# A change to a kernel

A Trainium2 kernel in Tile. Each change is traced through the code before it is run; then its result is given, and at the end why.

## The inputs

From the reference program:

~~~python
kernel_name = 'mk_adj_resnorm_d2_adj_64_78966a'
def setup_inputs(seed: int = 0):
    np.random.seed(seed)
    _w = jnp.asarray
    def _rec_inputs():
        import jax
        import jax.numpy as jnp
        _gk = jax.random.key(seed)
        x = -0.0005207 + 1.001 * jax.random.normal(jax.random.fold_in(_gk, 1), (16, 1024, 64), jnp.float32)
        _a = jax.random.bernoulli(jax.random.fold_in(_gk, 2), 0.00390625, (16, 1024, 1024))
        _a = jnp.logical_or(_a, jnp.swapaxes(_a, -1, -2))
        _a = jnp.logical_or(_a, jnp.eye(1024, dtype=bool))
        adj = _a.astype(jnp.int32)
        return x, adj
    x, adj = _rec_inputs()
    def _L0_gnn_setup():
        import jax, jax.numpy as jnp
        import numpy as np
        B, M, D, H, NBT = (256, 128, 64, 8, 5)
        NEG_SLOPE = 0.2
        key = jax.random.key(seed)
        ks = jax.random.split(key, 10)
        s = 1.0 / np.sqrt(D)
        sp = 1.0 / np.sqrt(D * H)
        return {'atom_embeddings': jax.random.normal(ks[0], (B, M, D), dtype=jnp.float32), 'edges': jax.random.randint(ks[1], (B, M, M), 0, NBT, dtype=jnp.int32), 'Wq': jax.random.normal(ks[2], (D, D * H), dtype=jnp.float32) * s, 'bq': jnp.zeros((D * H,), dtype=jnp.float32), 'Wk': jax.random.normal(ks[3], (D, D * H), dtype=jnp.float32) * s, 'bk': jnp.zeros((D * H,), dtype=jnp.float32), 'Wv': jax.random.normal(ks[4], (D, D * H), dtype=jnp.float32) * s, 'bv': jnp.zeros((D * H,), dtype=jnp.float32), 'edge_bias': jax.random.normal(ks[5], (NBT, H), dtype=jnp.float32) * 0.1, 'Wp': jax.random.normal(ks[6], (D * H, D), dtype=jnp.float32) * sp, 'bp': jnp.zeros((D,), dtype=jnp.float32)}
    _L0_gnn_all = _L0_gnn_setup()
    _L0_gnn_in = {k: v for k, v in _L0_gnn_all.items() if k in ('Wq', 'bq', 'Wk', 'bk', 'Wv', 'bv', 'edge_bias', 'Wp', 'bp', )}
    del _L0_gnn_all
    def _L1_gnn_setup():
        import jax, jax.numpy as jnp
        import numpy as np
        ALPHA = 0.2
        NEG_INF = -9000000000000000.0
        key = jax.random.key(seed)
        ks = jax.random.split(key, 6)
        B, N, F_IN, F_OUT = (4, 1024, 64, 64)
        h = jax.random.normal(ks[0], (B, N, F_IN), dtype=jnp.float32)
        adj = jax.random.randint(ks[1], (B, N, N), 0, 2, dtype=jnp.int32)
        lin_w = jax.random.normal(ks[2], (F_OUT, F_IN), dtype=jnp.float32) * (1.0 / np.sqrt(F_IN))
        lin_b = jax.random.normal(ks[3], (F_OUT,), dtype=jnp.float32) * 0.02
        W_w = jax.random.normal(ks[4], (F_OUT, 2 * F_OUT), dtype=jnp.float32) * (1.0 / np.sqrt(2 * F_OUT))
        a = jax.random.normal(ks[5], (F_OUT, 1), dtype=jnp.float32) * (1.414 / np.sqrt(F_OUT))
        return {'h': h, 'adj': adj, 'lin_w': lin_w, 'lin_b': lin_b, 'W_w': W_w, 'a': a}
    _L1_gnn_all = _L1_gnn_setup()
    _L1_gnn_in = {k: v for k, v in _L1_gnn_all.items() if k in ('lin_w', 'lin_b', 'W_w', 'a', )}
    del _L1_gnn_all
    return {
        "x": x,
        "adj": adj,
        "L0_gnn_Wq": _L0_gnn_in["Wq"],
        "L0_gnn_bq": _L0_gnn_in["bq"],
        "L0_gnn_Wk": _L0_gnn_in["Wk"],
        "L0_gnn_bk": _L0_gnn_in["bk"],
        "L0_gnn_Wv": _L0_gnn_in["Wv"],
        "L0_gnn_bv": _L0_gnn_in["bv"],
        "L0_gnn_edge_bias": _L0_gnn_in["edge_bias"],
        "L0_gnn_Wp": _L0_gnn_in["Wp"],
        "L0_gnn_bp": _L0_gnn_in["bp"],
        "L1_gnn_lin_w": _L1_gnn_in["lin_w"],
        "L1_gnn_lin_b": _L1_gnn_in["lin_b"],
        "L1_gnn_W_w": _L1_gnn_in["W_w"],
        "L1_gnn_a": _L1_gnn_in["a"],
    }
~~~

## The kernel

This version passes the check below. Parts that the changes do not touch are left out, as marked.

~~~python
from contextlib import ExitStack
import concourse.bass as bass
import concourse.tile as tile
from concourse import mybir
from concourse.bass import ds, ts
from concourse.masks import make_identity
from concourse._compat import with_exitstack
F32 = mybir.dt.float32
I32 = mybir.dt.int32
AF = mybir.ActivationFunctionType
ALU = mybir.AluOpType
NEG = -(2.0**100)
SLOPE = 0.2
EPS = 1e-5
GR = 8
SEG = 256
WIN = 34
# ... lines 18 to 27 left out
):
    nc = tc.nc
    B, N, D = x.shape
    H = edge_bias.shape[1]
    HD = H * D
    P = 128
    NT = N // P
# ... lines 35 to 38 left out
    cst = ctx.enter_context(tc.tile_pool(name="cst", bufs=1))
    dram = ctx.enter_context(tc.tile_pool(name="dram", bufs=2, space=bass.MemoryType.DRAM))
    fast = ExitStack()
    fst = fast.enter_context(tc.tile_pool(name="fst", bufs=1))
# ... lines 43 to 45 left out
    ident = cst.tile([P, P], F32, name="ident")
# ... lines 47 to 51 left out
    def sub(n):
        return slice(n * D, n * D + D)
# ... lines 54 to 59 left out
    def halves(name, cols_):
        t = fst.tile([P] + cols_, F32, tag=name, name=name)
        nc.gpsimd.memset(t, 0.0)
        return t
# ... lines 64 to 66 left out
    def head_T(w, name):
        t = tmp.tile([P, NC, D], F32, tag=name, name=name)
        for c in range(NC):
            pw = bank(f"{name}_{c}")
            nc.tensor.transpose(pw[:, 0, 0:D], w[:, ts(c, P)], ident[0:D, 0:D])
            nc.vector.tensor_copy(t[:, c, :], pw[:, 0, 0:D])
        return t
    wqT, wkT, wvT = (head_T(w, n) for w, n in ((wq_l, "wqT"), (wk_l, "wkT"), (wv_l, "wvT")))
    def columns(b, name):
        t = tmp.tile([P, NC], F32, tag=name, name=name)
        nc.sync.dma_start(t, b.rearrange("(c p) -> p c", p=P))
        return t
# ... lines 79 to 85 stand in the diff
    for h in range(H):
        c, r = h // 2, sub(h % 2)
        pw = bank(f"h_{h}")
        pc = bank(f"hc_{h}")
        for n in range(2):
            o = sub(n)
            nc.tensor.matmul(pw[o, 0, 0:D], wqT[r, c, :], wkT[r, c, :], start=True, stop=True)
            nc.tensor.matmul(pw[o, 1, 0:D], wvT[r, c, :], wp_l[r, c, :], start=True, stop=True)
# ... lines 94 to 100 stand in the diff
        nc.vector.tensor_scalar(qb[:, h : h + 1], pw[:, 2, 0:1], QS1, None, ALU.mult)
        nc.tensor.matmul(pc[0:1, 0, 0:1], bq_c[r, c : c + 1], bk_c[r, c : c + 1], start=True, stop=True)
        nc.vector.tensor_scalar(wc1[:, h : h + 1], pc[0:1, 0, 0:1], QS1, None, ALU.mult)
    eb1 = tmp.tile([1, H], F32, name="eb1")
    nc.sync.dma_start(eb1, edge_bias[1:2, :])
    nc.vector.tensor_tensor(wc1, wc1, eb1, ALU.add)
    wc_row = tmp.tile([1, 2, H, GR], F32, name="wc_row")
    for n in range(2):
        nc.vector.tensor_copy(wc_row[:, n, :, :], wc1.unsqueeze(2).to_broadcast([1, H, GR]))
    wcb = fst.tile([P, 1], F32, name="wcb")
    pw = bank("wcb")
    nc.tensor.matmul(
        pw[:, 0, 0:1], wc_row.rearrange("o n h i -> o (n h i)"), ones[0:1, 0:1], start=True, stop=True
# ... lines 114 to 119 stand in the diff
        nc.sync.dma_start(bp_c[sub(n), :], bp.unsqueeze(1))
        for c in range(NC):
# ... lines 122 to 128 stand in the diff
    nc.sync.dma_start(lb_c, lin_b.unsqueeze(1))
    pw = bank("ww")
    for n in range(2):
        nc.tensor.transpose(pw[0:D, n, 0:D], ww_l[:, ts(n, D)], ident[0:D, 0:D])
    wwT = tmp.tile([D, 2, D], F32, name="wwT")
    nc.vector.tensor_copy(wwT, pw[0:D, 0:2, 0:D])
    lin2 = halves("lin2", [2, D])
    w1h = halves("w1h", [2, D])
    w2d = fst.tile([P, D], F32, name="w2d")
    pw = bank("lin")
# ... lines 139 to 147 left out
    pw = bank("ub")
    nc.tensor.matmul(pw[0:1, 0, 0:D], lb_c, w12b, start=True, stop=True)
    ub_r = tmp.tile([1, 2, D], F32, name="ub_r")
    nc.vector.tensor_copy(ub_r[:, 0, :], pw[0:1, 0, 0:D])
    nc.sync.dma_start(ub_r[:, 1, :], lin_b.unsqueeze(0))
    rows_b = fst.tile([P, 2, D], F32, name="rows_b")
    pw = bank("rows_b")
# ... lines 155 to 168 stand in the diff
    one_i = tmp.tile([P, 1], I32, name="one_i")
    nc.vector.memset(one_i, 1)
    code_i = tmp.tile([P, 1], I32, name="code_i")
    nc.vector.tensor_scalar(ri, ri, GR - 1, None, ALU.bitwise_and)
    nc.vector.tensor_tensor(code_i, one_i, ri, ALU.logical_shift_left)
    nc.vector.tensor_scalar(code_i, code_i, LAST - 1, None, ALU.bitwise_and)
    code = fst.tile([P, 1], F32, name="code")
# ... lines 176 to 189 left out
    in_q = fst.tile([P, NQ], F32, name="in_q")
# ... lines 191 to 194 left out
    rep_q = fst.tile([P, NQ, H, GR], BF16, name="rep_q")
# ... lines 196 to 199 left out
    ident_b = fst.tile([P, P], BF16, name="ident_b")
# ... lines 201 to 207 left out
    bad = cst.tile([P, 1], F32, name="bad")
    nc.vector.memset(bad, 0.0)
    setup.close()
    CORNERS = ((0, 0), (1, 1), (0, 1), (1, 0))
    NG = N // GR
    NSEG = N // SEG
    SLOTS = P
    SHARE = 2 * WIN - CAP2
    FIRST = WIN - SHARE
    KEY = 2 * SEG
    KEPT = 40
    MULT = 4
    XX = mybir.AxisListType.X
    per = fast.enter_context(tc.tile_pool(name="g_per", bufs=1))
# ... lines 222 to 228 stand in the diff
        return ap[n * 512 : n * 512 + 512, :].rearrange("(t r) d -> r t d", r=D)
    def columns_T(ps, src):
        for t in range(NT):
            for n in range(2):
                nc.tensor.matmul(ps[sub(n), ts(t, D)], src[:, t, :], ident[:, sub(n)], start=True, stop=True)
    def rows_T(ps, src, w):
        for t in range(src.shape[1] // D):
# ... lines 236 to 242 stand in the diff
            nc.sync.dma_start(xs[sub(n), :, :], by_rows(x[b], n))
            nc.sync.dma_start(
                dg[sub(n), :], diag[n * 512 : n * 512 + 512].rearrange("(t r) -> r t", r=D)
            )
        flags = per.tile([P, 32], F32, tag="flags", name=f"flags_{b}")
# ... lines 248 to 252 left out
            ab = per.tile([P, NT, 2, SEG], BF16, tag="ab", name=f"ab_{b}_{hs}")
            for T in range(NT):
                ad = dbl.tile([P, 2, SEG], I32, tag="ad", bufs=3, name=f"ad_{b}_{hs}_{T}")
# ... lines 256 to 278 left out
        def ints(n, name):
            return per.tile([P, NSEG, n], I32, tag=name, name=f"{name}_{b}")
# ... lines 281 to 287 left out
        for j in range(MULT):
            less = ints(8, f"left{j + 1}")
# ... lines 290 to 298 left out
        src, dst = kb, ka
        for r in range(1, KEPT // 8):
# ... lines 301 to 304 left out
            src, dst = dst, src
# ... lines 306 to 310 left out
        nc.vector.tensor_copy(wv_[:, :, 0, :], lv[:, :, 0, 0:WIN])
        nc.vector.tensor_copy(wv_[:, :, 1, 0:SHARE], lv[:, :, 1, FIRST:WIN])
        nc.vector.tensor_copy(wv_[:, :, 1, SHARE:WIN], lv[:, :, 1, 0:FIRST])
        who = ints(WIN, "who")
        nc.vector.tensor_scalar(who, win, SHIFT, None, ALU.logical_shift_right)
# ... lines 316 to 322 stand in the diff
        hv = who.rearrange("p (s a) k -> p s a k", a=2)
        slot = per.tile([P, 2, CAP2], BF16, tag="slot", name=f"slot_{b}")
        nc.vector.tensor_copy(slot[:, :, 0:FIRST], hv[:, :, 0, 0:FIRST])
        nc.vector.tensor_tensor(slot[:, :, FIRST:WIN], hv[:, :, 0, FIRST:WIN], hv[:, :, 1, 0:SHARE], ALU.max)
        nc.vector.tensor_copy(slot[:, :, WIN:CAP2], hv[:, :, 1, SHARE:WIN])
        both = sml.tile([P, 2, SHARE], F32, tag="both", bufs=2, name=f"both_{b}")
# ... lines 329 to 333 left out
        rows_s = per.tile([P, NT, 2 * CAP2], BF16, tag="rows_s", name=f"rows_s_{b}")
        for n in range(2):
            for q in range(NQ):
                r = slice(D * n + GR * q, D * n + GR * q + GR)
                nc.sync.dma_start(
                    rows_s[r],
# ... lines 340 to 346 stand in the diff
        own = sml.tile([P, NT, GR], F32, tag="own", bufs=2, name=f"own_{b}")
        nc.vector.tensor_tensor(
            own, dgf.unsqueeze(2).to_broadcast([P, NT, GR]), own_i.unsqueeze(1).to_broadcast([P, NT, GR]), ALU.mult
        )
        nc.vector.tensor_scalar(mask[:, :, 2 * CAP2 : SLOTS], own, 0.0, NEG, ALU.is_equal, ALU.mult)
        nc.vector.tensor_scalar(dgf, dg, 2.0, None, ALU.is_ge)
        nc.vector.tensor_reduce(flags[:, 18:19], dgf, XX, ALU.max)
        fl = sml.tile([P, 1], F32, tag="fl", bufs=2, name=f"fl_{b}")
        nc.vector.tensor_reduce(fl, flags, XX, ALU.max)
        nc.vector.tensor_scalar(fl, fl, 0.5, None, ALU.is_ge)
# ... lines 357 to 368 stand in the diff
    def gather(b, t, layer, t3, own_T, col_d):
        nm = f"{b}_{layer}_{t}"
        cb = dbl.tile([P, NSEG, 2, NQ, WIN], BF16, tag="cb", bufs=3, name=f"cb_{nm}")
        nc.sync.dma_start(
            cb.rearrange("p s n q k -> p (s n q k)"),
            col_d[t].rearrange("s n q k -> (s n q k)").unsqueeze(0).to_broadcast([P, NSEG * 2 * NQ * WIN]),
        )
        f = []
        for j in range(2):
            fj = dbl.tile([P, NSEG, 2, NQ, WIN], BF16, tag="f", bufs=4, name=f"f_{nm}_{j}")
            nc.vector.tensor_scalar(
                fj.rearrange("p s n q k -> p (s n q k)"), cb.rearrange("p s n q k -> p (s n q k)"),
# ... lines 381 to 387 stand in the diff
        for hs in range(2):
            pg = ps_g.tile([P, NQ, CAP2], F32, tag="g", name=f"pg_{nm}_{hs}")
            for a_ in range(2):
                for j in range(2):
                    for k in range(3):
                        cuts = (0, SHARE, WIN) if a_ and j + k == 0 else (0, WIN)
                        for at, to in zip(cuts, cuts[1:]):
                            for n in range(2):
                                nc.tensor.matmul(
                                    pg[sub(n), :, FIRST * a_ + at : FIRST * a_ + to],
                                    t3[:, k, 4 * hs + 2 * a_ + j, :], f[j][:, 2 * hs + a_, n, :, at:to],
                                    start=(a_ + j + k == 0), stop=(a_ + j + k == 4),
                                )
            dst = xg[:, :, hs * CAP2 : hs * CAP2 + CAP2]
            if hs and layer:
                nc.vector.tensor_copy(dst, pg)
            else:
# ... lines 405 to 411 stand in the diff
                nc.tensor.transpose(pt[:, q, :], xg[:, 4 * m + q, :], ident)
            nc.scalar.copy(xn[:, ts(m, 4), :], pt)
        return xn
    def norm(dst, y, nm):
        mv = sml.tile([P, NT, 2], F32, tag="mv", bufs=2, name=f"mv_{nm}")
        for j in range(NT):
            s6 = sml.tile([P, 6], F32, tag="st", name=f"st_{nm}_{j}")
            nc.vector.bn_stats(s6, y[:, j, :])
            nc.vector.bn_aggr(mv[:, j, :], s6)
        sd = sml.tile([P, NT], F32, tag="sd", name=f"sd_{nm}")
        nc.scalar.activation(sd, mv[:, :, 1], AF.Sqrt, bias=eps)
        rs = sml.tile([P, NT], F32, tag="rs", name=f"rs_{nm}")
# ... lines 424 to 487 stand in the diff
                        ls[:, q, :], ls[:, q, :], AF.Exp, bias=neg[:, q : q + 1], accum_out=den[:, q : q + 1]
# ... lines 489 to 660 stand in the diff
    nc.vector.tensor_copy(any_bad, pbad[0:1, 0:1])
    fast.close()
    def all_pairs(dcst, one, two, wide, rows, small, ps_s, ps_t, ps_o):
        w_aug = []
        for n, (w, b) in enumerate(((wq, bq), (wk, bk), (wv, bv))):
# ... lines 666 to 681 left out
        pt = ps_t.tile([P, 4, P], F32, tag="t", name="pt_w")
# ... lines 683 to 694 left out
        a_win = dcst.tile([P, 62], F32, name="a_win")
# ... lines 696 to 712 left out
        step = dcst.tile([P, H], F32, name="step")
# ... lines 714 to 726 left out
            t = one.tile([D + 1, N], F32, tag="xT", name=name)
# ... lines 728 to 738 left out
        def normalise(dst, y, mv, name):
            sd = small.tile([P, NT], F32, tag="sd", name=f"sd_{name}")
            nc.scalar.activation(sd, mv[:, :, 1], AF.Sqrt, bias=eps)
            rs = small.tile([P, NT], F32, tag="rs", name=f"rs_{name}")
# ... lines 743 to 747 left out
        def transpose_into(dst, src, name):
            for c in range(NT // 4):
                pt = ps_t.tile([P, 4, P], F32, tag="t", name=f"pt_{name}_{c}")
# ... lines 751 to 756 left out
        def layer0(b, xs):
            xT = with_ones(xs, "xT0")
# ... lines 759 to 776 left out
            def kinds(T):
                oh = wide.tile([P, 4, N], F32, tag="wide", name=f"oh_{T}")
                for q in range(4):
                    ad = rows.tile([P, N], I32, tag="adj", bufs=3, name=f"ad_{T}_{q}")
                    src = adj[ds(b, 1), T * P + 32 * q : T * P + 32 * q + 32, :].rearrange("o p n -> (o p) n")
# ... lines 782 to 789 left out
            def scores(T, c):
                ss = [ps_s.tile([P, N], F32, tag="s", name=f"s_{T}_{c}_{r}") for r in range(2)]
# ... lines 792 to 806 left out
                ls, ms = [], []
                for r in range(2):
# ... lines 809 to 814 left out
                    mx = small.tile([P, 1], F32, tag="mx", name=f"mx_{T}_{c}_{r}")
                    nc.vector.tensor_tensor_reduce(
                        out=lr, in0=ss[r], in1=up, op0=ALU.add, op1=ALU.max, scale=1.0, scalar=-3.0e38,
                        accum_out=mx,
                    )
                    nm = small.tile([P, 1], F32, tag="nm", name=f"nm_{T}_{c}_{r}")
# ... lines 821 to 824 left out
            def weights(T, c, ls, ms):
                for r in range(2):
                    sm = small.tile([P, 1], F32, tag="sm", name=f"sm_{T}_{c}_{r}")
                    nc.scalar.activation(ls[r], ls[r], AF.Exp, bias=ms[r], accum_out=sm)
                    rs = small.tile([P, 1], F32, tag="ri", name=f"ri_{T}_{c}_{r}")
                    nc.vector.reciprocal(rs, sm)
                    nc.vector.tensor_scalar(ls[r], ls[r], rs, None, ALU.mult)
            def attend(T, c, ls):
                g, it = divmod(T, GI)
                if it == 0:
                    pT[c] = two.tile([P, 2, NT, GI * P], F32, tag="pT", name=f"pT_{g}_{c}")
                for r in range(2):
                    transpose_into(pT[c][:, r, :, ts(it, P)], ls[r], f"{T}_{c}_{r}")
                if it < GI - 1:
                    return
                if c == 0:
                    oT[g] = two.tile([P, NC, GI * P], F32, tag="oT", name=f"oT_{g}")
                po = ps_o.tile([P, 512], F32, tag="o", name=f"po_{g}_{c}")
                for j in range(NT):
                    for r in range(2):
                        h = 2 * c + r
                        nc.tensor.matmul(
                            po[r * D : r * D + D, : GI * P], v[:, j, h * D : h * D + D], pT[c][:, r, j, :],
                            start=(j == 0), stop=(j == NT - 1),
                        )
                nc.vector.tensor_copy(oT[g][:, c, :], po[:, : GI * P])
                if c < NC - 1:
                    return
                for i in range(GI):
                    t = g * GI + i
                    pj = ps_o.tile([P, 512], F32, tag="o", name=f"pj_{t}")
                    for cc in range(NC):
                        nc.tensor.matmul(
                            pj[:, :D], oT[g][:, cc, ts(i, P)], wp_sb[:, cc, :], start=(cc == 0), stop=False
                        )
                    nc.tensor.matmul(pj[:, :D], ones[0:1, :], bp_sb, start=False, stop=True)
                    nc.vector.tensor_tensor(y[:, t, :], pj[:, :D], xs[:, t, :], ALU.add)
                    moments(mv, y, t, f"0_{t}")
            late = None
            for g in range(NT // GI):
                for c in range(NC):
                    for it in range(GI):
                        T = g * GI + it
                        ls, ms = scores(T, c)
# ... lines 869 to 916 left out
                mx = small.tile([P, 1], F32, tag="mx", name=f"mx1_{T}")
# ... lines 918 to 921 left out
                ng = small.tile([P, 1], F32, tag="nm", name=f"nm1_{T}")
# ... lines 923 to 928 left out
            def attend(T, lr, rs):
                pT = two.tile([P, NT, P], F32, tag="pT", name=f"pT1_{T}")
                transpose_into(pT, lr, f"1_{T}")
                po = ps_o.tile([P, 512], F32, tag="o", name=f"po1_{T}")
                for j in range(NT):
                    nc.tensor.matmul(
                        po[:, :D], pT[:, j, :], hp[:, j, :], start=(j == 0), stop=(j == NT - 1)
                    )
                nc.vector.tensor_scalar(o[:, T, :], po[:, :D], rs, None, ALU.mult)
# ... lines 938 to 986 left out
    with ExitStack() as st:
        pools = [
            st.enter_context(tc.tile_pool(name=n, bufs=k))
            for n, k in (("dcst", 1), ("one", 1), ("two", 2), ("wide", 3), ("rows", 4), ("small", 6))
        ]
        pools += [
            st.enter_context(tc.tile_pool(name=n, bufs=2, space=bass.MemoryType.PSUM))
# ... lines 994 to 1002 left out
_OUTS = [((16, 1024, 64), "float32")]
def kernel(**inputs):
# ... lines 1005 to 1011 left out
    for name in _INS:
        a = _np.ascontiguousarray(inputs[name])
        arrays[f"in_{name}_dram"] = a
        args.append(nc.dram_tensor(f"in_{name}_dram", a.shape, _mybir.dt.from_np(a.dtype), kind="ExternalInput").ap())
    for i, (shape, dtype) in enumerate(_OUTS):
        dt = _mybir.dt.from_np(_np.dtype(dtype))
        args.append(nc.dram_tensor(f"out_{i}_dram", shape, dt, kind="ExternalOutput").ap())
# ... lines 1019 to 1021 left out
    got = tuple(r.results[0][f"out_{i}_dram"] for i in range(len(_OUTS)))
    return got[0]
~~~

## The check

Each version is built for the chip and then run in the instruction-level simulator with its race detector on. The run must end, and the outputs must be finite and agree with the reference within bounds. A version can fail by a data race, a semaphore race, a deadlock, NaN or inf, wrong values, a read of memory that it has not written, or a refusal by the build. The simulator fills memory that was never written with NaN and refuses most reads of bytes that still belong to an earlier tile. Tile gives a tile its slot at its first write; tiles of one tag take their slots in the order in which the code first writes them, while other ready work may be reordered; a deadlock over slots is found when the kernel is built. The race detector takes semaphore waits and drains, with what follows from them, as order. Queue order serves between TensorE's matmuls and transposes, except in the row-tile case below; on another engine it does not order a compute instruction's write after an earlier compute instruction's read, whatever the distance. It also counts as data races, when nothing orders them, two engines on one PSUM bank and 32-partition quadrant, reads included; two matmuls from different row tiles of one tiling mode into one bank and quadrant; and two Pool instructions in which different Q7 cores both read or both write the same 16 partitions, the cores being counted from each operand's start partition. A wait on an engine's compute instruction covers its earlier compute instructions. Most reads of SBUF or PSUM bytes last written under another tensor's name are refused, padding included.

## Change 1, to the kernel above

~~~diff
--- before.py
+++ after.py
@@ -79,7 +79,7 @@
     bq_c, bk_c, bv_c = (columns(b, n) for b, n in ((bq, "bq_c"), (bk, "bk_c"), (bv, "bv_c")))
     QS1 = 1.0 / float(D) ** 0.5
     aqk = halves("aqk", [2, H, D])
-    wvp = halves("wvp", [H, 2, D])
+    wvp = fst.tile([P, H, D], F32, name="wvp")
     qb = fst.tile([P, H], F32, name="qb")
     wc16 = halves("wc16", [2, GR, 2, H, GR])
     wc1 = tmp.tile([1, H], F32, name="wc1")
@@ -94,7 +94,7 @@
             nc.tensor.matmul(pw[o, 2, 0:1], wkT[r, c, :], bq_c[r, c : c + 1], start=True, stop=True)
             nc.tensor.matmul(pw[o, 3, 0:1], wqT[r, c, :], bk_c[r, c : c + 1], start=True, stop=True)
             nc.vector.tensor_scalar(aqk[o, n, h, :], pw[o, 0, 0:D], QS1, None, ALU.mult)
-            nc.vector.tensor_copy(wvp[o, h, n, :], pw[o, 1, 0:D])
+            nc.vector.tensor_copy(wvp[o, h, :], pw[o, 1, 0:D])
             for c_ in range(2):
                 for i in range(GR):
                     nc.vector.tensor_scalar(wc16[o, c_, i, c_, h, i : i + 1], pw[o, 3, 0:1], QS1, None, ALU.mult)
@@ -114,6 +114,7 @@
     )
     nc.vector.tensor_copy(wcb, pw[:, 0, 0:1])
     bpv = fst.tile([P, 1], F32, name="bpv")
+    nc.vector.memset(bpv, 0.0)
     bp_c = tmp.tile([P, 1], F32, name="bp_c")
     pw = bank("bpv")
     for n in range(2):
@@ -122,7 +123,9 @@
             nc.tensor.matmul(
                 pw[sub(n), 0, 0:1], wp_l[:, c, :], bv_c[:, c : c + 1], start=(c == 0), stop=(c == NC - 1)
             )
-    nc.vector.tensor_tensor(bpv, pw[:, 0, 0:1], bp_c, ALU.add)
+    nc.vector.tensor_tensor(bpv[0:D, :], pw[0:D, 0, 0:1], bp_c[0:D, :], ALU.add)
+    two_i = fst.tile([P, D], F32, name="two_i")
+    nc.vector.tensor_tensor(two_i, ident[:, 0:D], ident[:, D:P], ALU.add)
     lin_l = load_w(lin_w, "lin_l", D, D)
     ww_l = load_w(w_w, "ww_l", D, 2 * D)
     lb_c = tmp.tile([D, 1], F32, name="lb_c")
@@ -155,14 +158,12 @@
     nc.tensor.matmul(pw[:, 0, 0 : 2 * D], ones[0:1, :], ub_r.rearrange("o k d -> o (k d)"), start=True, stop=True)
     nc.vector.tensor_copy(rows_b.rearrange("p k d -> p (k d)"), pw[:, 0, 0 : 2 * D])
     NQ = D // GR
-    a_win = halves("a_win", [2 * P - 2 * GR])
+    a_two = halves("a_two", [2, 2, 2, GR])
     a_c = tmp.tile([P, 1], F32, name="a_c")
-    for n in range(2):
-        nc.sync.dma_start(a_c[sub(n), :], a)
-        nc.vector.tensor_scalar(
-            a_win[sub(n), P - 2 * GR + GR * n : P - GR + GR * n], a_c[sub(n), :].to_broadcast([D, GR]), 1.0 - SLOPE, None,
-            ALU.mult,
-        )
+    for c in range(2):
+        nc.sync.dma_start(a_c[sub(c), :], a)
+        for p in range(2):
+            nc.vector.tensor_scalar(a_two[sub(c), p, p, c, :], a_c[sub(c), :].to_broadcast([D, GR]), 1.0 - SLOPE, None, ALU.mult)
     NGT = P // GR
     ri = tmp.tile([P, 1], I32, name="ri")
     nc.gpsimd.iota(ri, [[0, 1]], base=0, channel_multiplier=1)
@@ -222,7 +223,7 @@
     dbl = fast.enter_context(tc.tile_pool(name="g_dbl", bufs=2))
     sml = fast.enter_context(tc.tile_pool(name="g_sml", bufs=4))
     ps_g = fast.enter_context(tc.tile_pool(name="ps_g", bufs=2, space=bass.MemoryType.PSUM))
-    ps_s = fast.enter_context(tc.tile_pool(name="ps_s0", bufs=2, space=bass.MemoryType.PSUM))
+    ps_s = fast.enter_context(tc.tile_pool(name="ps_s0", bufs=1, space=bass.MemoryType.PSUM))
     ps_p = fast.enter_context(tc.tile_pool(name="ps_p", bufs=2, space=bass.MemoryType.PSUM))
     ps_z = fast.enter_context(tc.tile_pool(name="ps_z", bufs=1, space=bass.MemoryType.PSUM))
     def by_rows(ap, n):
@@ -236,7 +237,7 @@
             for n in range(2):
                 nc.tensor.matmul(ps[sub(n), t, :], src[:, ts(t, D)], w(n), start=True, stop=True)
     def prepare(b, res):
-        xs = dbl.tile([P, NT, D], F32, tag="xs", name=f"xs_{b}")
+        xs = dbl.tile([P, NT, D], F32, tag="xs", bufs=3, name=f"xs_{b}")
         dg = sml.tile([P, NT], I32, tag="dg", bufs=2, name=f"dg_{b}")
         diag = adj[b].rearrange("r c -> (r c)")[0 : N * N : N + 1]
         for n in range(2):
@@ -316,7 +317,7 @@
         nc.vector.tensor_scalar(win, win, KEY - 1, None, ALU.bitwise_and)
         col = per.tile([P, NSEG, WIN], BF16, tag="col", name=f"col_{b}")
         nc.vector.scalar_tensor_tensor(col, who, 0.5, win, ALU.is_ge, ALU.mult)
-        col_d = dram.tile([NT, NSEG, 2, NQ, WIN], BF16, tag="col_d", name=f"col_d_{b}")
+        col_d = dram.tile([NT, NSEG, 2, NQ, WIN], BF16, tag="col_d", bufs=4, name=f"col_d_{b}")
         for n in range(2):
             for s in range(NSEG):
                 nc.sync.dma_start(col_d[:, s, n], col[sub(n), s, :])
@@ -340,7 +341,7 @@
                     slot_d[sub(n), :].rearrange("(t q) k -> q t k", q=NQ)[q].unsqueeze(0)
                     .to_broadcast([GR, NT, 2 * CAP2]),
                 )
-        mask = dbl.tile([P, NT, SLOTS], BF16, tag="mask", bufs=3, name=f"mask_{b}")
+        mask = dbl.tile([P, NT, SLOTS], BF16, tag="mask", bufs=4, name=f"mask_{b}")
         nc.vector.tensor_scalar(mask[:, :, 0 : 2 * CAP2], rows_s, code, NEG, ALU.not_equal, ALU.mult)
         dgf = sml.tile([P, NT], F32, tag="dgf", bufs=2, name=f"dgf_{b}")
         nc.vector.tensor_scalar(dgf, dg, 1.0, None, ALU.is_ge)
@@ -357,12 +358,12 @@
         nc.vector.tensor_tensor(bad, bad, fl, ALU.max)
         res[b] = (xs, col_d, mask)
     def thirds(src, tag, nm):
-        t3 = dbl.tile([P, 3, NT, D], BF16, tag=tag, name=f"{tag}_{nm}")
+        t3 = dbl.tile([P, 3, NT, D], BF16, tag=tag, bufs=3, name=f"{tag}_{nm}")
         rest = src
         for k in range(3):
             nc.gpsimd.tensor_copy(t3[:, k, :, :], rest)
             if k < 2:
-                less = dbl.tile([P, NT, D], F32, tag="less", name=f"less_{tag}_{nm}_{k}")
+                less = dbl.tile([P, NT, D], F32, tag="less", bufs=1, name=f"less_{tag}_{nm}_{k}")
                 nc.gpsimd.tensor_tensor(less, rest, t3[:, k, :, :], ALU.subtract)
                 rest = less
         return t3
@@ -381,7 +382,7 @@
                 jrow[:, j : j + 1], None, ALU.is_equal,
             )
             f.append(fj)
-        xg = dbl.tile([P, NQ, SLOTS], F32, tag="xg", bufs=4, name=f"xg_{nm}")
+        xg = dbl.tile([P, NQ, SLOTS], F32, tag=f"xg{layer}", bufs=2, name=f"xg_{nm}")
         nc.gpsimd.tensor_copy(
             xg[:, :, 2 * CAP2 : SLOTS], own_T[:, ts(t, D)].rearrange("p (q i) -> p q i", i=GR)
         )
@@ -405,7 +406,7 @@
                 nc.scalar.copy(dst, pg)
         return xg
     def by_slots(xg, nm):
-        xn = dbl.tile([P, NQ, P], F32, tag="xn", bufs=4, name=f"xn_{nm}")
+        xn = dbl.tile([P, NQ, P], F32, tag=f"xn{nm[0]}", bufs=2, name=f"xn_{nm}")
         for m in range(2):
             pt = ps_p.tile([P, 4, P], F32, tag="p", name=f"pt_{nm}_{m}")
             for q in range(4):
@@ -424,64 +425,70 @@
         nc.vector.reciprocal(rs, sd)
         nc.gpsimd.tensor_tensor(dst, y, mv[:, :, 0:1].to_broadcast([P, NT, D]), ALU.subtract)
         nc.gpsimd.tensor_tensor(dst, dst, rs.unsqueeze(2).to_broadcast([P, NT, D]), ALU.mult)
-    def layer0(b, xs, col_d, mask, res):
-        t3 = thirds(xs, "x3", f"0_{b}")
-        xT = dbl.tile([P, 512], F32, tag="xT", name=f"xT_{b}")
-        px = ps_g.tile([P, 512], F32, tag="g", name=f"px_{b}")
-        columns_T(px, xs)
-        nc.scalar.copy(xT, px)
-        rowc = dbl.tile([P, 2, NG // 4], F32, tag="rowc", name=f"rowc_{b}")
-        prc = [ps_g.tile([P, NG // 4], F32, tag="g", name=f"prc_{b}_{n}") for n in range(2)]
-        for j in range(2 * GR):
+    class Layer0:
+        def __init__(self, b):
+            self.b, (self.xs, self.col_d, self.mask) = b, edges[b]
+            self.t3 = thirds(self.xs, "x3", f"0_{b}")
+            self.xT = dbl.tile([P, 512], F32, tag="xT0", name=f"xT_{b}")
+            px = ps_g.tile([P, 512], F32, tag="g", name=f"px_{b}")
+            columns_T(px, self.xs)
+            nc.scalar.copy(self.xT, px)
+            self.mx = dbl.tile([P, 2, NG // 4], F32, tag="mx", name=f"mx_{b}")
+            self.y = dbl.tile([P, NT, D], F32, tag="y", name=f"y0_{b}")
+            self.xg, self.qp, self.xn, self.ls, self.w, self.zT = {}, {}, {}, {}, {}, {}
+        def constants(self):
+            b = self.b
+            self.rowc = dbl.tile([P, 2, NG // 4], F32, tag="rowc", name=f"rowc_{b}")
+            prc = [ps_g.tile([P, NG // 4], F32, tag="g", name=f"prc_{b}_{n}") for n in range(2)]
+            for j in range(2 * GR):
+                for n in range(2):
+                    nc.tensor.matmul(
+                        prc[n], wc16[sub(n), j // GR, j % GR, :, :, :].rearrange("p c h i -> p (c h i)"),
+                        self.xT[sub(n), :].rearrange("p (g j) -> p j g", j=2 * GR)[:, j, :],
+                        start=(j == 0), stop=(j == 2 * GR - 1),
+                    )
             for n in range(2):
-                nc.tensor.matmul(
-                    prc[n], wc16[sub(n), j // GR, j % GR, :, :, :].rearrange("p c h i -> p (c h i)"),
-                    xT[sub(n), :].rearrange("p (g j) -> p j g", j=2 * GR)[:, j, :],
-                    start=(j == 0), stop=(j == 2 * GR - 1),
-                )
-        for n in range(2):
-            nc.vector.tensor_scalar(rowc[:, n, :], prc[n], wcb, None, ALU.add)
-        mx = dbl.tile([P, 2, NG // 4], F32, tag="mx", name=f"mx_{b}")
-        y = dbl.tile([P, NT, D], F32, tag="y", name=f"y0_{b}")
-        yield
-        zTs = {}
-        def fetch(t):
-            xg = gather(b, t, 0, t3, xT, col_d)
-            qp = dbl.tile([P, NQ, H, GR], F32, tag="qp", name=f"qp_{b}_{t}")
-            pq = ps_g.tile([P, H, D], F32, tag="g", name=f"pq_{b}_{t}")
+                nc.vector.tensor_scalar(self.rowc[:, n, :], prc[n], wcb, None, ALU.add)
+        def fetch(self, t):
+            nm = f"{self.b}_{t}"
+            self.xg[t] = gather(self.b, t, 0, self.t3, self.xT, self.col_d)
+            qp = dbl.tile([P, NQ, H, GR], F32, tag="qp", name=f"qp_{nm}")
+            pq = ps_g.tile([P, H, D], F32, tag="g", name=f"pq_{nm}")
             for h in range(H):
                 for n in range(2):
-                    nc.tensor.matmul(pq[sub(n), h, :], aqk[:, n, h, :], xT[:, ts(t, D)], start=True, stop=True)
+                    nc.tensor.matmul(pq[sub(n), h, :], aqk[:, n, h, :], self.xT[:, ts(t, D)], start=True, stop=True)
             nc.vector.tensor_tensor(
                 qp.rearrange("p q h i -> p h q i"), pq.rearrange("p h (q i) -> p h q i", i=GR),
                 qb.unsqueeze(2).unsqueeze(3).to_broadcast([P, H, NQ, GR]), ALU.add,
             )
-            return xg, qp
-        def weigh(t, xg, qp):
-            ls_ = []
-            ss_ = [ps_s.tile([P, 4, SLOTS], F32, tag="s", name=f"s_{b}_{t}_{n}") for n in range(2)]
+            self.qp[t] = qp
+        def weigh(self, t):
+            xg, qp = self.xg[t], self.qp.pop(t)
+            both = ps_s.tile([P, 2, 4, SLOTS], F32, tag="s", name=f"s_{self.b}_{t}")
             for k in range(2):
                 for p in range(4):
                     for n, c_ in CORNERS:
                         q = 2 * p + c_
-                        w, src = (rep_q[sub(n), q, :, :], mask[sub(n), t, :]) if k else (qp[sub(n), q, :, :], xg[sub(n), q, :])
+                        w, src = (
+                            (rep_q[sub(n), q, :, :], self.mask[sub(n), t, :]) if k else (qp[sub(n), q, :, :], xg[sub(n), q, :])
+                        )
                         nc.tensor.matmul(
-                            ss_[n][sub(c_), p, :], w.rearrange("p h i -> p (h i)"), src,
+                            both[sub(c_), n, p, :], w.rearrange("p h i -> p (h i)"), src,
                             start=(k + p == 0), stop=(k + p == 4),
                         )
+            self.ls[t] = []
             for n in range(2):
-                nm = f"{b}_{t}_{n}"
-                ss = ss_[n]
+                nm = f"{self.b}_{t}_{n}"
                 at = 4 * t
                 sc = dbl.tile([P, 4, SLOTS], F32, tag="sc", name=f"sc_{nm}")
                 nc.vector.tensor_tensor(
-                    sc, ss, rowc[:, n, at : at + 4].unsqueeze(2).to_broadcast([P, 4, SLOTS]), ALU.add
+                    sc, both[:, n, :, :], self.rowc[:, n, at : at + 4].unsqueeze(2).to_broadcast([P, 4, SLOTS]), ALU.add
                 )
                 ls = dbl.tile([P, 4, SLOTS], F32, tag="ls", bufs=4, name=f"ls_{nm}")
                 nc.vector.scalar_tensor_tensor(ls, sc, SLOPE, sc, ALU.mult, ALU.max)
-                nc.vector.tensor_reduce(mx[:, n, at : at + 4], ls, XX, ALU.max)
+                nc.vector.tensor_reduce(self.mx[:, n, at : at + 4], ls, XX, ALU.max)
                 neg = sml.tile([P, 4], F32, tag="neg", name=f"neg_{nm}")
-                nc.vector.tensor_scalar(neg, mx[:, n, at : at + 4], -1.0, None, ALU.mult)
+                nc.vector.tensor_scalar(neg, self.mx[:, n, at : at + 4], -1.0, None, ALU.mult)
                 den = sml.tile([P, 4], F32, tag="den", name=f"den_{nm}")
                 for q in range(4):
                     nc.scalar.activation(
@@ -489,172 +496,211 @@
                     )
                 nc.vector.reciprocal(den, den)
                 nc.gpsimd.tensor_tensor(ls, ls, den.unsqueeze(2).to_broadcast([P, 4, SLOTS]), ALU.mult)
-                ls_.append(ls)
-            return ls_, by_slots(xg, f"0_{b}_{t}")
-        def attend(t, ls_, xn):
-            zz = ps_z.tile([P, NQ, D], F32, tag="z", name=f"z_{b}_{t}")
-            w_ = []
-            for n in range(2):
-                nm = f"{b}_{t}_{n}"
+                self.ls[t].append(ls)
+        def turn(self, t):
+            self.xn[t] = by_slots(self.xg.pop(t), f"0_{self.b}_{t}")
+        def turn_weights(self, t):
+            self.w[t] = []
+            for n, ls in enumerate(self.ls.pop(t)):
+                nm = f"{self.b}_{t}_{n}"
                 pt = ps_p.tile([P, 4, P], F32, tag="p", name=f"pp_{nm}")
                 for p in range(4):
-                    nc.tensor.transpose(pt[:, p, :], ls_[n][:, p, :], ident)
+                    nc.tensor.transpose(pt[:, p, :], ls[:, p, :], ident)
                 w = dbl.tile([P, 4, P], F32, tag="w", bufs=3, name=f"w_{nm}")
                 nc.scalar.copy(w, pt)
-                w_.append(w)
+                self.w[t].append(w)
+        def attend(self, t):
+            xn, w_ = self.xn.pop(t), self.w.pop(t)
+            zz = ps_z.tile([P, NQ, D], F32, tag="z", name=f"z_{self.b}_{t}")
             for q in range(NQ):
                 for n in range(2):
                     nc.tensor.matmul(
                         zz[sub(n), q, :], xn[:, q, sub(n)], w_[n][:, q // 2, sub(q % 2)], start=True, stop=True
                     )
             if t % 2 == 0:
-                zTs[t // 2] = dbl.tile([P, H, 2, NQ, GR], F32, tag="zT", name=f"zT_{b}_{t}")
-            zT = zTs[t // 2]
-            nc.scalar.copy(zT[:, :, t % 2, :, :].rearrange("p h q i -> p q h i"), zz.rearrange("p q (h i) -> p q h i", i=GR))
-            if t % 2:
-                po = ps_g.tile([P, P], F32, tag="g", name=f"po_{b}_{t}")
-                for h in range(H):
+                self.zT = dbl.tile([P, H, 2, NQ, GR], F32, tag="zT", bufs=1, name=f"zT_{self.b}_{t}")
+            nc.scalar.copy(
+                self.zT[:, :, t % 2, :, :].rearrange("p h q i -> p q h i"), zz.rearrange("p q (h i) -> p q h i", i=GR)
+            )
+        def heads(self, t):
+            po = ps_s.tile([P, 2, 4, SLOTS], F32, tag="s", name=f"po_{self.b}_{t}")
+            for h in range(H // 2):
+                for n, c_ in CORNERS:
                     nc.tensor.matmul(
-                        po, wvp[:, h, :, :].rearrange("p n d -> p (n d)"), zT[:, h, :, :, :].rearrange("p o q i -> p (o q i)"),
-                        start=(h == 0), stop=(h == H - 1),
+                        po[sub(c_), n, 0, :], wvp[sub(n), 2 * h + c_, :],
+                        self.zT[sub(n), 2 * h + c_, :, :, :].rearrange("p o q i -> p (o q i)"),
+                        start=(h == 0), stop=(h == H // 2 - 1),
                     )
-                aT = dbl.tile([P, P], F32, tag="aT", name=f"aT_{b}_{t}")
-                nc.scalar.activation(aT, po, AF.Identity, bias=bpv)
-                pr = ps_g.tile([P, 2, D], F32, tag="g", name=f"pr_{b}_{t}")
-                rows_T(pr, aT, lambda n: ident[:, sub(n)])
-                nc.vector.tensor_tensor(y[:, t - 1 : t + 1, :], pr, xs[:, t - 1 : t + 1, :], ALU.add)
-        got, put = {}, {}
-        for t in range(NT + 2):
-            if t < NT:
-                got[t] = fetch(t)
-            if 0 <= t - 1 < NT:
-                put[t - 1] = weigh(t - 1, *got.pop(t - 1))
-            if t >= 2:
-                attend(t - 2, *put.pop(t - 2))
-            yield
-        low = sml.tile([P, 1], F32, tag="low", bufs=2, name=f"low_{b}")
-        nc.vector.tensor_reduce(low, mx.rearrange("p n g -> p (n g)"), XX, ALU.min)
-        nc.vector.tensor_scalar(low, low, NEG / 100.0, None, ALU.is_lt)
-        nc.vector.tensor_tensor(bad, bad, low, ALU.max)
-        x1 = dbl.tile([P, NT, D], F32, tag="x1", name=f"x1_{b}")
-        norm(x1, y, f"0_{b}")
-        res[b] = x1
-    def layer1(b, x1, col_d, mask):
-        t3 = thirds(x1, "x3", f"1_{b}")
-        px = ps_g.tile([P, 512], F32, tag="g", name=f"px1_{b}")
-        columns_T(px, x1)
-        xT = dbl.tile([P, 512], F32, tag="xT", name=f"xT1_{b}")
-        nc.scalar.copy(xT, px)
-        pu = ps_g.tile([P, NT, D], F32, tag="g", name=f"pu_{b}")
-        for t in range(NT):
-            for n in range(2):
-                nc.tensor.matmul(pu[sub(n), t, :], xT[:, ts(t, D)], w1h[:, n, :], start=True, stop=True)
-        u = per.tile([P, NT, D], F32, tag="u", name=f"u_{b}")
-        nc.vector.tensor_tensor(u, pu, rows_b[:, 0:1, :].to_broadcast([P, NT, D]), ALU.add)
-        rden = dbl.tile([P, NT], F32, tag="rden", name=f"rden_{b}")
-        o_ = per.tile([P, NT, D], F32, tag="o", name=f"o_{b}")
-        yield
-        def fetch(t):
-            nm = f"{b}_{t}"
+            self.aT = dbl.tile([P, 2, P], F32, tag="aT", name=f"aT_{self.b}_{t}")
+            nc.scalar.activation(self.aT, po[:, :, 0, :], AF.Identity, bias=bpv)
+        def rows(self, t):
+            pr = ps_g.tile([P, 2, D], F32, tag="g", name=f"pr_{self.b}_{t}")
+            for o in range(2):
+                for n in range(2):
+                    nc.tensor.matmul(pr[sub(n), o, :], self.aT[:, n, ts(o, D)], two_i, start=True, stop=True)
+            nc.vector.tensor_tensor(self.y[:, t - 1 : t + 1, :], pr, self.xs[:, t - 1 : t + 1, :], ALU.add)
+        def end(self):
+            low = sml.tile([P, 1], F32, tag="low", bufs=2, name=f"low_{self.b}")
+            nc.vector.tensor_reduce(low, self.mx.rearrange("p n g -> p (n g)"), XX, ALU.min)
+            nc.vector.tensor_scalar(low, low, NEG / 100.0, None, ALU.is_lt)
+            nc.vector.tensor_tensor(bad, bad, low, ALU.max)
+            x1 = dbl.tile([P, NT, D], F32, tag="x1", name=f"x1_{self.b}")
+            norm(x1, self.y, f"0_{self.b}")
+            return x1
+    class Layer1:
+        def __init__(self, b, x1):
+            self.b, self.x1, (_, self.col_d, self.mask) = b, x1, edges[b]
+            px = ps_g.tile([P, 512], F32, tag="g", name=f"px1_{b}")
+            columns_T(px, x1)
+            self.xT = dbl.tile([P, 512], F32, tag="xT1", name=f"xT1_{b}")
+            nc.scalar.copy(self.xT, px)
+            self.t3 = thirds(x1, "x3", f"1_{b}")
+            self.rden = dbl.tile([P, NT], F32, tag="rden", name=f"rden_{b}")
+            self.o = dbl.tile([P, NT, D], F32, tag="o", name=f"o_{b}")
+            self.xg, self.xn, self.e, self.r, self.rows_, self.aT = {}, {}, {}, {}, {}, {}
+        def sums(self):
+            pu = ps_g.tile([P, NT, D], F32, tag="g", name=f"pu_{self.b}")
+            for t in range(NT):
+                for n in range(2):
+                    nc.tensor.matmul(pu[sub(n), t, :], self.xT[:, ts(t, D)], w1h[:, n, :], start=True, stop=True)
+            self.u = dbl.tile([P, NT, D], F32, tag="u", name=f"u_{self.b}")
+            nc.vector.tensor_tensor(self.u, pu, rows_b[:, 0:1, :].to_broadcast([P, NT, D]), ALU.add)
+        def fetch(self, t):
+            nm = f"{self.b}_{t}"
             ub = dbl.tile([P, NQ, D], F32, tag="ub", name=f"ub_{nm}")
             nc.gpsimd.tensor_tensor(
-                ub, u[:, t, :].unsqueeze(1).to_broadcast([P, NQ, D]), in_q.unsqueeze(2).to_broadcast([P, NQ, D]),
+                ub, self.u[:, t, :].unsqueeze(1).to_broadcast([P, NQ, D]), in_q.unsqueeze(2).to_broadcast([P, NQ, D]),
                 ALU.mult,
             )
             rw = dbl.tile([P, SLOTS], F32, tag="rw", name=f"rw_{nm}")
-            nc.vector.tensor_scalar(rw, mask[:, t, :], 0.0, None, ALU.is_equal)
-            return ub, rw, gather(b, t, 1, t3, xT, col_d)
-        def weigh(t, ub, rw, xg):
-            nm = f"{b}_{t}"
-            acc = ps_z.tile([P, 512], F32, tag="e", name=f"e_{nm}")
-            pe = acc[:, 0:SLOTS]
-            pz_ = [ps_s.tile([P, 4, SLOTS], F32, tag="s", name=f"pz_{nm}_{n}") for n in range(2)]
+            nc.vector.tensor_scalar(rw, self.mask[:, t, :], 0.0, None, ALU.is_equal)
+            self.rows_[t] = ub, rw
+            self.xg[t] = gather(self.b, t, 1, self.t3, self.xT, self.col_d)
+        def project(self, t):
+            xg, (ub, rw) = self.xg[t], self.rows_.pop(t)
+            pz = ps_s.tile([P, 2, 4, SLOTS], F32, tag="s", name=f"pz_{self.b}_{t}")
             for n, c_ in CORNERS:
                 nc.tensor.matmul(
-                    pz_[n][sub(c_), :, :], w2d[sub(n), :],
+                    pz[sub(c_), n, :, :], w2d[sub(n), :],
                     xg[sub(n), :, :].rearrange("p (g c) k -> p c g k", c=2)[:, c_, :, :], start=True, stop=False,
                 )
             for p in range(4):
                 for n, c_ in CORNERS:
                     nc.tensor.matmul(
-                        pz_[n][sub(c_), p, :], ub[sub(n), 2 * p + c_, :], rw[sub(n), :], start=False, stop=(p == 3)
+                        pz[sub(c_), n, p, :], ub[sub(n), 2 * p + c_, :], rw[sub(n), :], start=False, stop=(p == 3)
                     )
+            self.r[t] = []
             for n in range(2):
-                pz = pz_[n]
-                r = dbl.tile([P, 4, SLOTS], F32, tag="r", bufs=3, name=f"r_{nm}_{n}")
-                nc.scalar.activation(r, pz, AF.Relu)
-                nc.vector.scalar_tensor_tensor(r, pz, SLOPE / (1.0 - SLOPE), r, ALU.mult, ALU.add)
-                for p in range(4):
-                    at = P - 2 * GR - D * n - 2 * GR * p
-                    nc.tensor.matmul(pe, a_win[:, at : at + P], r[:, p, :], start=(n + p == 0), stop=False)
-            nc.tensor.matmul(pe, ident_b, mask[:, t, :], start=False, stop=True)
+                r = dbl.tile([P, 4, SLOTS], F32, tag="r", bufs=3, name=f"r_{self.b}_{t}_{n}")
+                nc.scalar.activation(r, pz[:, n, :, :], AF.Relu)
+                nc.vector.scalar_tensor_tensor(r, pz[:, n, :, :], SLOPE / (1.0 - SLOPE), r, ALU.mult, ALU.add)
+                self.r[t].append(r)
+        def turn(self, t):
+            self.xn[t] = by_slots(self.xg.pop(t), f"1_{self.b}_{t}")
+        def weigh(self, t):
+            nm = f"{self.b}_{t}"
+            pe = ps_z.tile([P, SLOTS], F32, tag="e", name=f"e_{nm}")
+            r = self.r.pop(t)
+            for k in range(3):
+                for f in range(4):
+                    o = slice(32 * f, 32 * f + 32)
+                    if k < 2:
+                        w, src = a_two[:, k, :, :, :].rearrange("p k c i -> p (k c i)"), r[f // 2][:, 2 * (f % 2) + k, :]
+                    else:
+                        w, src = ident_b[:, o], self.mask[:, t, :]
+                    nc.tensor.matmul(pe[o, :], w, src, start=(k == 0), stop=(k == 2))
             m1 = sml.tile([P, 1], F32, tag="m1", name=f"m1_{nm}")
             nc.vector.tensor_reduce(m1, pe, XX, ALU.max)
             nc.vector.tensor_scalar(m1, m1, -1.0, None, ALU.mult)
             e = dbl.tile([P, SLOTS], F32, tag="e", name=f"e_{nm}")
-            nc.scalar.activation(e, pe, AF.Exp, bias=m1, accum_out=rden[:, t : t + 1])
-            return e, acc, by_slots(xg, f"1_{b}_{t}")
-        def attend(t, e, acc, xn):
-            nm = f"{b}_{t}"
+            nc.scalar.activation(e, pe, AF.Exp, bias=m1, accum_out=self.rden[:, t : t + 1])
+            self.e[t] = e
+        def turn_weights(self, t):
+            nm = f"{self.b}_{t}"
             pt = ps_p.tile([P, 4, P], F32, tag="p", name=f"pt1_{nm}")
-            nc.tensor.transpose(pt[:, 0, :], e, ident)
+            nc.tensor.transpose(pt[:, 0, :], self.e[t], ident)
             eT = dbl.tile([P, P], F32, tag="eT", name=f"eT_{nm}")
             nc.vector.tensor_copy(eT, pt[:, 0, :])
-            pa = acc[:, 256 : 256 + D]
+            self.e[t] = eT
+        def attend(self, t):
+            nm = f"{self.b}_{t}"
+            xn, eT = self.xn.pop(t), self.e.pop(t)
+            pa = ps_g.tile([P, D], F32, tag="g", name=f"pa_{nm}")
             for q in range(NQ):
                 for n in range(2):
                     nc.tensor.matmul(
                         pa[sub(n), ts(q, GR)], xn[:, q, sub(n)], eT[:, D * n + GR * q : D * n + GR * q + GR],
                         start=True, stop=True,
                     )
-            aT = dbl.tile([P, D], F32, tag="aT1", name=f"aT1_{nm}")
-            nc.scalar.copy(aT, pa)
-            pr = acc[:, 384 : 384 + D].unsqueeze(1)
-            rows_T(pr, aT, lambda n: lin2[:, n, :])
+            self.aT[t] = dbl.tile([P, D], F32, tag="aT1", name=f"aT1_{nm}")
+            nc.scalar.copy(self.aT[t], pa)
+        def rows(self, t):
+            nm = f"{self.b}_{t}"
+            pr = ps_g.tile([P, 1, D], F32, tag="g", name=f"pr1_{nm}")
+            rows_T(pr, self.aT.pop(t), lambda n: lin2[:, n, :])
             rs = sml.tile([P, 1], F32, tag="rs1", name=f"rs1_{nm}")
-            nc.vector.reciprocal(rs, rden[:, t : t + 1])
+            nc.vector.reciprocal(rs, self.rden[:, t : t + 1])
             nc.vector.scalar_tensor_tensor(
-                o_[:, t, :], pr[:, 0, :], rs, rows_b[:, 1, :], ALU.mult, ALU.add
+                self.o[:, t, :], pr[:, 0, :], rs, rows_b[:, 1, :], ALU.mult, ALU.add
             )
-        got, put = {}, {}
-        for t in range(NT + 2):
-            if t >= 2:
-                attend(t - 2, *put.pop(t - 2))
-            if t < NT:
-                got[t] = fetch(t)
-            if 0 <= t - 1 < NT:
-                put[t - 1] = weigh(t - 1, *got.pop(t - 1))
-            yield
-        y = dbl.tile([P, NT, D], F32, tag="y", name=f"y1_{b}")
-        ex = per.tile([P, NT, D], F32, tag="u", name=f"ex_{b}")
-        nc.vector.tensor_scalar(ex, o_, 0.0, None, ALU.min)
-        nc.scalar.activation(ex, ex, AF.Exp)
-        nc.vector.tensor_scalar(o_, o_, 0.0, None, ALU.max)
-        nc.vector.scalar_tensor_tensor(y, ex, -1.0, o_, ALU.add, ALU.add)
-        nc.gpsimd.tensor_tensor(y, y, x1, ALU.add)
-        norm(o_, y, f"1_{b}")
-        for n in range(2):
-            nc.sync.dma_start(by_rows(out[b], n), o_[sub(n), :, :])
-    edges, x1s = {}, {}
+        def end(self):
+            b, o = self.b, self.o
+            y = per.tile([P, NT, D], F32, tag="y1", name=f"y1_{b}")
+            ex = per.tile([P, NT, D], F32, tag="ex", name=f"ex_{b}")
+            nc.vector.tensor_scalar(ex, o, 0.0, None, ALU.min)
+            nc.scalar.activation(ex, ex, AF.Exp)
+            nc.vector.tensor_scalar(o, o, 0.0, None, ALU.max)
+            nc.vector.scalar_tensor_tensor(y, ex, -1.0, o, ALU.add, ALU.add)
+            nc.gpsimd.tensor_tensor(y, y, self.x1, ALU.add)
+            norm(o, y, f"1_{b}")
+            for n in range(2):
+                nc.sync.dma_start(by_rows(out[b], n), o[sub(n), :, :])
+    LAG = NT + 4
+    edges, l0, l1 = {}, {}, {}
+    pieces = {}
+    def at(layers, step, name):
+        b, t = divmod(step, NT)
+        if b in layers:
+            getattr(layers[b], name)(t)
     for _ in prepare(0, edges):
         pass
-    for b in range(B + 1):
-        work = []
-        if b < B:
-            xs, col_d, mask = edges[b]
-            work.append(layer0(b, xs, col_d, mask, x1s))
-        if b:
-            work.append(layer1(b - 1, x1s[b - 1], *edges[b - 1][1:]))
-        layers = list(work)
+    l0[0] = Layer0(0)
+    l0[0].constants()
+    for g in range(NT * B + LAG + 3):
+        at(l1, g - LAG - 3, "rows")
+        if (g - 3) % 2:
+            at(l0, g - 3, "rows")
+        at(l0, g - 1, "weigh")
+        at(l0, g, "fetch")
+        at(l1, g - LAG - 1, "project")
+        at(l0, g - 1, "turn")
+        at(l1, g - LAG - 1, "turn")
+        at(l0, g - 2, "turn_weights")
+        at(l1, g - LAG - 2, "turn_weights")
+        at(l1, g - LAG - 1, "weigh")
+        at(l1, g - LAG, "fetch")
+        at(l0, g - 2, "attend")
+        at(l1, g - LAG - 2, "attend")
+        if (g - 2) % 2:
+            at(l0, g - 2, "heads")
+        b, t = divmod(g, NT)
+        if t == 2 and 0 < b <= B:
+            l1[b - 1] = Layer1(b - 1, l0.pop(b - 1).end())
+        if t == 3 and 0 < b <= B:
+            l1[b - 1].sums()
+        if t == 6 and b > 1:
+            l1.pop(b - 2).end()
         if b + 1 < B:
-            work.append(prepare(b + 1, edges))
-        while work:
-            for w in list(work):
-                try:
-                    for _ in range(1 if w in layers else 3):
-                        next(w)
-                except StopIteration:
-                    work.remove(w)
+            if t == 0:
+                pieces[b + 1] = prepare(b + 1, edges)
+            for _ in range(3 if t < 3 else 2):
+                next(pieces[b + 1], None)
+            if t == 6:
+                for _ in pieces[b + 1]:
+                    pass
+                l0[b + 1] = Layer0(b + 1)
+            if t == 7:
+                l0[b + 1].constants()
     any_bad = cst.tile([1, 1], I32, name="any_bad")
     pbad = ps_g.tile([P, 512], F32, tag="g", name="pbad")
     nc.tensor.matmul(pbad[0:1, 0:1], bad, ones[:, 0:1], start=True, stop=True)
~~~

### Trace

1. The diff, in order.
 - `wvp` becomes `[P, H, D]`, written `wvp[o, h, :]`.
 - `bpv` gets a memset and then an add on partitions 0:64; `two_i` `[P, 64]` is new.
 - `a_win` becomes `a_two` `[P, 2, 2, 2, 8]`.
 - `ps_s` goes to `bufs=1`.
 - `xs` gets `bufs=3`, `col_d` 4, `mask` 4, `x3` 3, and `less` 1.
 - `xg` and `xn` get one tag per layer with 2 slots each.
 - `layer0` and `layer1` become classes; `s` is a two-bank tile; `zT` has 1 slot; `aT` is `[P, 2, P]`.
 - `u`, `o`, `xT0`, `xT1`, `y1`, `ex` change pool or tag.
 - A single loop over `g` with `LAG = 12` drives everything.

2. `wvp`: does each half get written? The loop runs `n` over both halves with `wvp[o, h, :]` from `pw[o, 1, 0:D]`, for all eight `h`. Every element has a writer.

3. `bpv` and `two_i`. The upper half of `bpv` is 0 and the lower half is the real bias. `two_i[p, d]` is 1 where p mod 64 = d. In `heads`, `po[sub(c_), n, 0, :]` sums heads of parity `c_`; `rows` multiplies `aT[:, n, ts(o, D)]` by `two_i`, which adds both parities, and the bias enters once. The values agree with the old form.

4. `a_two`. For k and f, the lhsT has 2·2·8 = 32 columns, nonzero at k' = k, with block c on partitions `sub(c)`. Output partition is 32f + 16k + 8c + i. The source `r[f // 2][:, 2 * (f % 2) + k, :]` is n = f//2, p = 2(f%2)+k, whose q = 2p + c gives 64n + 8q = 32f + 16k + 8c. They match. Each quadrant has its own start at k = 0, and a `first_mm` clears only the quadrants it writes, so the four interleaved groups stay apart. All use the full 128 rows, so no two row tiles meet.

5. PSUM total. `g` is 2 banks, `s` is 2·4·128·4 = 4096 bytes = 2 banks with one slot, `p` 2, `z` 1 and `e` 1: 8 in all. In `weigh`, `heads` and `project` the row tile is `sub(n)` and the bank is `n`, so different row tiles stay in different banks. The read `po[:, :, 0, :]` crosses two banks; the Trainium skill's advanced-details page says TRN2 can read multiple banks in one instruction.

6. `thirds`, now with `less` at `bufs=1`, by hand.
 - k = 0: `rest = src`. `t3[:, 0]` is copied. `less_..._0` is first written by `nc.gpsimd.tensor_tensor(less, rest, t3[:, k, :, :], ALU.subtract)` and takes the only slot. Then `rest = less`.
 - k = 1: `t3[:, 1]` is copied from `less_..._0`. `k < 2` still holds, so a new tile `less_..._1` of the same tag is made. Its first write is the subtract whose `rest` is `less_..._0`.
 - k = 2: `t3[:, 2]` is copied from `less_..._1`.

7. Can the second subtract get a slot? `less_..._1` needs the slot of `less_..._0`. That slot is released only after every accessor of `less_..._0`, and one of those accessors is this same subtract, which reads it as `rest`. The instruction must therefore finish before it may be given its output address. No other slot exists under `less`, because the tag includes neither layer nor k. Before the change `dbl` gave it the pool's 2 slots, which let 0 and 1 be live together.

8. Could the two tiles be treated as one in-place buffer? They are two separate `dbl.tile` calls with different names, and the code writes `less` and reads `rest`; nothing printed declares them the same tile. The cycle stands. It is met on the first call, `l0[0] = Layer0(0)`, and depends on no ordering of other work.

9. The other rotating tags, at step g. `xg0`: `fetch(g)` while `xg[g-1]` waits for `turn(g-1)`: 2 live, 2 slots. `xn0`: `turn(g-1)` while `xn[g-2]` waits for `attend`: 2. `ls`: `weigh(g-1)` makes 2 while 2 of g-2 wait for `turn_weights`: 4 slots. `w`: 2 of 3. `zT`: written at an even and an odd step, and `heads` reads it before the next even step writes. `xg1`: `turn(g-LAG-1)` comes before `fetch(g-LAG)`.

10. Per-batch tiles. `xs[b]` is read until `rows` at g = 8b+10, while `xs[b+2]` is loaded from g = 8b+8: 3 live. `mask[b]` is read until layer 1's `weigh` at g = 8b+20, while `prepare(b+3)` starts at 8b+16: at most 4 live, 4 slots. `x3`: L1(b) at 8b+10 takes the slot of L0(b), last read by the fetch at 8b+7; L0(b+1) at 8b+6 takes that of L1(b-2), last read at 8b+3. All close.

11. Loop ends. Layer1(b) is made at 8b+10, `sums` runs at 8b+11, the first fetch at 8b+12. The last g is 142: step 127 does `rows`, then b = 17, t = 6 calls `l1.pop(15).end()`. Negative steps give a negative b, absent from the dicts. Python runs through.

12. SBUF space. The growth is roughly +4 KiB for `xT0`/`xT1`, +8 for `u`, `o`, `y1`, `ex`, +7 for `xs`, `mask`, `x3`, +1 for `aT`, against about -8 for `zT`, `less`, `wvp`: net near 11 to 12 KiB per partition. The left-out tiles prevent a total, so this remains open and does not carry the verdict.

13. Weighing. The layouts, bank assignments and pipeline lags hold. The fault is the single `less` slot: one instruction reads the tile whose release it must await. It is certain on every schedule and arises in the first `thirds` call. The forecast is that the build's slot allocation finds a deadlock; a refusal for space is the lesser alternative.

Verdict before the run: it deadlocks (chance of passing: 4 in 100).

### Result

The version deadlocked.

~~~text
DeadlockException: Deadlock detected!
Tile less_x3_0_0_1_890 (needed by I-891, InstTensorTensor from kernel.py::367) is waiting for a slot of tag 'less' of pool 'g_dbl' (bufs=1); all of that tag's slots are held by less_x3_0_0_0_887.
Tile xs_3_5510 (needed by I-5512, InstDMACopy from kernel.py::244) is waiting for a slot of tag 'xs' of pool 'g_dbl' (bufs=3); all of that tag's slots are held by xs_0_669, xs_1_1034, xs_2_2875.
Tile xg_0_0_2_1319 (needed by I-1320, InstTensorCopy from kernel.py::386) is waiting for a slot of tag 'xg0' of pool 'g_dbl' (bufs=2); all of that tag's slots are held by xg_0_0_0_957, xg_0_0_1_1135.
Tile ab_1_1_1245 (needed by I-1248, InstTensorScalarPtr from kernel.py::260) is waiting for a slot of tag 'ab' of pool 'g_per' (bufs=1); all of that tag's slots are held by ab_1_0_1045.
Tile flags_2_2881 (needed by I-2882, InstMemset from kernel.py::249) is waiting for a slot of tag 'flags' of pool 'g_per' (bufs=1); all of that tag's slots are held by flags_1_1040.
Tile dgf_4_11243 (needed by I-11244, InstTensorScalarPtr from kernel.py::347) is waiting for a slot of tag 'dgf' of pool 'g_sml' (bufs=2); all of that tag's slots are held by dgf_2_4719, dgf_3_7981.
Tile ad_1_1_3_1446 (needed by I-1447, InstDMACopy from kernel.py::257) is waiting for a slot of tag 'ad' of pool 'g_dbl' (bufs=3); all of that tag's slots are held by ad_1_1_0_1246, ad_1_1_1_1249, ad_1_1_2_1442.
Tile pq_0_0_1016 (needed by I-1017, InstMatmult from kernel.py::459) is waiting for a slot of tag 'g' of pool 'ps_g' (bufs=2); all of that tag's slots are held by pg_0_0_0_0_959, pg_0_0_0_1_987.
Tile rw_0_2_4568 (needed by I-4569, InstTensorScalarPtr from kernel.py::576) is waiting for a slot of tag 'rw' of pool 'g_dbl' (bufs=2); all of that tag's slots are held by rw_0_0_3880, rw_0_1_4212.
[cut]
~~~

## Trying a fix

Steps 6 and 7 found this fault. The first line says it: `less_x3_0_0_1_890`, needed by I-891, the subtract at kernel.py::367, waits for the one `less` slot of `g_dbl`, held by `less_x3_0_0_0_887`. A repair can use a second slot, a tag of its own for the next tile, or one tile updated in place.

~~~diff
--- before.py
+++ after.py
@@ -360,9 +360,9 @@
     def thirds(src, tag, nm):
         t3 = dbl.tile([P, 3, NT, D], BF16, tag=tag, bufs=3, name=f"{tag}_{nm}")
+        less = dbl.tile([P, NT, D], F32, tag="less", bufs=1, name=f"less_{tag}_{nm}")
         rest = src
         for k in range(3):
             nc.gpsimd.tensor_copy(t3[:, k, :, :], rest)
             if k < 2:
-                less = dbl.tile([P, NT, D], F32, tag="less", bufs=1, name=f"less_{tag}_{nm}_{k}")
                 nc.gpsimd.tensor_tensor(less, rest, t3[:, k, :, :], ALU.subtract)
                 rest = less
~~~

One tile now serves a whole `thirds` call, so the second subtract needs no new slot. It works element by element on one access pattern and follows the copy that wrote its other input, so the values hold. The next call's tile waits only for earlier copies. The single slot stays, costing no SBUF. Space, still open in step 12 at about 11 KiB of growth, is the main risk, then a slot or value fault in left-out lines. Chance of passing: 77 in 100.

The patched version passed the check.

The pass confirms that one `less` tile per `thirds` call clears the deadlock, and that space, left open in step 12, fits. The patched version was not run on a chip. The patch cures the fault and keeps every part of the change, the single slot included; it gives up no overlap inside a call, since the k = 1 subtract already had to follow the copy of `t3[:, 1]`. The forecast's "waits only for earlier copies" is too narrow: the slot's release waits for every accessor, the two subtracts included.

## Why change 1 failed

The deciding rule joins two facts: the check gives a tile its slot at the first write, and a slot is released only after all accessors of its holder. An instruction that reads the holder and first writes the next tile of a one-slot tag therefore waits on itself. Before the change, the pool's 2 slots held both tiles.

The waits on other tags in the message are likely consequences: `t3` is never finished, so the gathers' matmuls and what follows them stall.

On a chip. The build stops while the instructions are being ordered, so no program exists and nothing reaches a chip.

The trace in hindsight. Steps 6 to 8 decided it, and they hold. Recounted: PSUM is 2 + 2 + 2 + 1 + 1 = 8 banks; the last `g` is 142; `mask[b]` is read until 8b+20, after `prepare(b+3)` starts at 8b+16, and its tag has 4 slots; the space growth is 20 - 8 = 12 KiB, slightly less with `a_two` and `two_i`. Step 12 rested on left-out tiles and stayed open; the patched version, which differs only in `less` and keeps one slot for it, fits. Its pass also bears out, within the check, the trace's reading of the rotating tags, row tiles and loop ends. No second fault showed.

To carry over. When a tag has only one slot, look for an instruction that reads the previous tile of that tag and first writes the next one; such a tag needs at least two slots, unless the next tile gets a tag of its own or one tile is updated in place where the instruction allows it, as this element-by-element subtract does.
